# A change to a kernel

A Trainium2 kernel in raw Bass. Each change is traced through the code before it is run; then its result is given, and at the end why.

## The inputs

From the reference program:

~~~python
kernel_name = 'mk_macaron_d1_jaxref_r8_e4ce5d'
~~~

The reference program's inputs, by name, type and shape:

~~~text
L0_attn_x: float32 [2, 512, 256]
L0_attn_ln1_g: float32 [256]
L0_attn_ln1_b: float32 [256]
L0_attn_ln2_g: float32 [256]
L0_attn_ln2_b: float32 [256]
L0_attn_tm_decay: float32 [256]
L0_attn_tm_first: float32 [256]
L0_attn_tm_mk: float32 [1, 1, 256]
L0_attn_tm_mv: float32 [1, 1, 256]
L0_attn_tm_mr: float32 [1, 1, 256]
L0_attn_Wk: float32 [256, 256]
L0_attn_Wv: float32 [256, 256]
L0_attn_Wr: float32 [256, 256]
L0_attn_Wo: float32 [256, 256]
L0_attn_cm_mk: float32 [1, 1, 256]
L0_attn_cm_mr: float32 [1, 1, 256]
L0_attn_Wkey: float32 [1024, 256]
L0_attn_Wval: float32 [256, 1024]
L0_attn_Wcr: float32 [256, 256]
L0_ffn_router_w: float32 [8, 256]
L0_ffn_shared_gate: float32 [176, 256]
L0_ffn_shared_up: float32 [176, 256]
L0_ffn_shared_down: float32 [256, 176]
L0_ffn_w_gate: float32 [8, 176, 256]
L0_ffn_w_up: float32 [8, 176, 256]
L0_ffn_w_down: float32 [8, 256, 176]
~~~

## The kernel

This version passes the check below. Parts that the changes do not touch are left out, as marked.

~~~python
from contextlib import ExitStack
import concourse.bass as bass
import numpy as np
from concourse import mybir
B, S, H = 2, 512, 256
E, I, TOPK = 8, 176, 2
FF = 4 * H
P = 128
T = S // P
KH = H // P
EC = E * I // P
RUN = P // E
SC = 3
TAIL = I - P
HALF = P // 2
ROUTER_AT = TAIL
QUAD = 32
QUAD_AT = ROUTER_AT // QUAD * QUAD
MC = FF // P
SLOTS = 4
LN_OF_PASS = [0, 1, 6, 7]
LN_OF_MIX = [2, 4]
LN_OF_CHAN = [3, 5]
BLOCK_OF_LN = [0, 1, 0, 0, 1, 1, 0, 1]
EPS = 1e-5
NO_HISTORY = -1e38
ACT_NORMS = {1: (1, 3), 2: (1, 3), 6: (1, 3), 7: (1, 3)}
FILL = 6
G1, B1, G2, B2, FIRST, MIX_R, MIX_K, MIX_V, CMIX_K, CMIX_R = range(10)
NVEC = 10
def ring_steps():
    def experts(j, lo, hi):
        return [("expert", j, c) for c in range(lo, hi)]
    def shared(j, s):
        return [("shared", j, s)]
    def mix(w, b):
        return [(w, b, 0)]
    def key(b, lo, hi):
        return [("key", b, i) for i in range(lo, hi)]
# ... lines 40 to 47 left out
RING = ring_steps()
STEP = {step: n for n, step in enumerate(RING)}
ACT_READS = {"shared": 1, "expert": 1, "r": 2, "k": 0, "v": 0, "key": 2}
DVE_READS = {"shared": 1, "expert": 1, "r": 0, "k": 2, "v": 2, "key": 2}
def act_reads(n):
    return sum(ACT_READS[kind] + (kind == "shared" and i == 0) for kind, _, i in RING[:n + 1])
def dve_reads(n):
    return sum(DVE_READS[kind] for kind, _, _ in RING[:n + 1])
def act_normed(q, t):
    return sum(n < q or u <= t for n, tiles in ACT_NORMS.items() if n <= q for u in tiles)
def dve_normed(q, t):
    return T * q + t + 1 - act_normed(q, t)
def offsets_made(q, h):
    return sum(2 for n in range(q) if n in ACT_NORMS or n in LN_OF_PASS) + h + 1
def macaron_kernel(nc, x_d, expert_gu_d, expert_down_d, shared_gu_d, shared_down_d,
                   rkv_d, wo_d, cr_d, key_d, val_d, vec_d, ident_d, out_d):
    f32, f32r, bf16 = mybir.dt.float32, mybir.dt.float32r, mybir.dt.bfloat16
    ALU, ACT, AX = mybir.AluOpType, mybir.ActivationFunctionType, mybir.AxisListType
    ctx = ExitStack()
    with ctx:
        def sb(name, shape, dt=f32):
            return ctx.enter_context(nc.sbuf_tensor(name, shape, dt))
        def sem(name):
            return ctx.enter_context(nc.semaphore(name))
# ... lines 72 to 91 left out
        X = sb("X", [P, B, T, H])
# ... lines 93 to 120 left out
        comb_all = sb("comb_all", [P, B, S], bf16)
# ... lines 122 to 132 left out
        cr_in = e2_inv
        logitsT = delta[:, 0, :]
        sig_f = cr_in
        shared_down = e2[:, 0, 0:2 * H]
        shared_tail = [silu_hi[:, 2 * b, :] for b in range(B)]
        shared_main_hi = [silu_hi[:, 2 * b + 1, :] for b in range(B)]
        shared_main_lo = [silu_lo[:, 2 * b + 1, :] for b in range(B)]
        key_in = e2
        sig_cr = inner[:, 3:7, :].rearrange("p c s -> p (c s)").bitcast(f32).rearrange("p (t h) -> p t h", h=H)
        sig_key = inner[:, EC - 4:EC, :].rearrange("p c s -> p (c s)").bitcast(f32).rearrange("p (n s) -> p n s", s=S)
        rwkv = ww_rel
        inner_first = mixed[:].rearrange("p w k s -> p (w k s)").bitcast(bf16)[:, 0:EC * S].rearrange("p (c s) -> p c s", s=S)
        inner_of = [inner_first, inner]
        bank = [ctx.enter_context(nc.psum_tensor(f"bank{n}", [P, S], f32)) for n in range(8)]
        OUT, TR = 4, 6
        SPREAD = (OUT + 1, TR + 1)
        def ring_bank(n, side):
            return bank[2 * side + n % 2]
        def tok(n, t):
            return bank[n + t // 2][:, (t % 2) * H:(t % 2 + 1) * H]
        def out_tok(j, t):
            return tok(TR, 0) if (j, t) == (3, 3) else tok(OUT, t)
        def pair_of(buf, q):
            return buf[:, 2 * q:2 * q + 2, :].rearrange("p t h -> p (t h)")
        x0_loaded = [sem(f"x0_loaded{h}") for h in range(2)]
        x1_loaded = sem("x1_loaded")
        ident_loaded = sem("ident_loaded")
        vec_loaded = sem("vec_loaded")
        shared_loaded = sem("shared_loaded")
        shared_down_loaded = sem("shared_down_loaded")
        GROUPS = [(0, 2), (2, 5), (5, 8), (8, 11)]
# ... lines 164 to 178 left out
        actT_lo_ready = sem("actT_lo_ready")
# ... lines 180 to 183 left out
        comb_ready = sem("comb_ready")
# ... lines 185 to 196 left out
        y_ready = sem("y_ready")
# ... lines 198 to 201 left out
        actT_bf_ready = sem("actT_bf_ready")
# ... lines 203 to 206 left out
        comb_all_ready = sem("comb_all_ready")
# ... lines 208 to 221 left out
        residual_scale_ready = sem("residual_scale_ready")
# ... lines 223 to 226 left out
        x12_ready = sem("x12_ready")
# ... lines 228 to 238 left out
        def x_half(b, h):
            return x_d[b].rearrange("(t p) h -> p t h", p=P)[:, 2 * h:2 * h + 2, :]
# ... lines 241 to 263 left out
        def _(pool):
            g = nc.gpsimd
            def inv_std(q, halves=range(2)):
                for h in halves:
                    tiles = slice(2 * h, 2 * h + 2)
                    pool.wait_ge(var_ready, 2 * q + h + 1)
                    g.tensor_tensor(rstd[:, q, 0, tiles], var_eps[:, q, 0, tiles], minus_half[:, tiles],
                                    ALU.pow).then_inc(rstd_ready, 1)
                    if q:
                        residual_scalars(q, h)
                if q == 0:
                    for h in halves:
                        residual_scalars(q, h)
                if q in LN_OF_MIX:
                    g.tensor_tensor(rstd[:, q, 1, :], var_eps[:, q, 1, :], minus_half[:, :],
                                    ALU.pow).then_inc(inner_rstd_ready, 1)
            def residual_scalars(q, h):
                tiles = slice(2 * h, 2 * h + 2)
                if q in ACT_NORMS or q in LN_OF_PASS:
                    pool.wait_ge(rstd_ready, 2 * q + h + 1)
                    g.tensor_tensor(mean_rstd[:, q, tiles], mv[:, q, tiles, 0], rstd[:, q, 0, tiles],
                                    ALU.mult).then_inc(mean_rstd_ready, 1)
                    pool.wait_ge(mean_rstd_ready, offsets_made(q, h))
                    g.tensor_scalar(neg_mean_rstd[:, q, tiles], mean_rstd[:, q, tiles], -1.0, None,
                                    ALU.mult).then_inc(offset_made, 1)
                if q in LN_OF_PASS:
                    j = LN_OF_PASS.index(q)
                    g.tensor_scalar(residual_scale[:, j, tiles], rstd[:, q, 0, tiles], 0.5, 1.0,
                                    ALU.mult, ALU.add).then_inc(residual_scale_ready, 1)
                    g.tensor_scalar(residual_offset[:, j, tiles], mean_rstd[:, q, tiles], -0.5, None,
                                    ALU.mult).then_inc(residual_scale_ready, 1)
            def split_key_weights(n):
                kh, kl = (w[:, :, :].rearrange("p k m -> p (k m)") for w in (key_hi, key_lo))
                cols = slice(n * S, (n + 1) * S)
                pool.wait_ge(key_w_hi_ready, n + 1)
                g.tensor_tensor(kl[:, cols], key_stage[:, cols], kh[:, cols].bitcast(f32),
                                ALU.subtract).then_inc(key_w_lo_ready, 1)
            def split_value_weights(n):
                pool.wait_ge(val_hi_ready, 1)
                vh, vl = (w[:, :, :].rearrange("p m h -> p (m h)") for w in (val_hi, val_lo))
                cols = slice(n * S, (n + 1) * S)
                g.tensor_tensor(vl[:, cols], val_stage[:, cols], vh[:, cols].bitcast(f32),
                                ALU.subtract).then_inc(val_lo_ready, 1)
            def split_shared(j, s):
                if s == 0:
                    if j == 0:
                        pool.wait_ge(shared_down_lo_ready, 1)
                    if j == 1:
                        pool.wait_ge(key_w_lo_ready, 1)
                    if j == 2:
                        pool.wait_ge(x12_ready, 2)
                    if j == 3:
                        pool.wait_ge(shared_inner_lo_ready, 2 * 3)
                pool.wait_ge(shared_inner_hi_ready, 2 * j + s + 1)
                rows = slice(HALF, P) if s == 0 else slice(0, P)
                hi = (shared_main_hi if s else shared_tail)[j % 2][rows, :]
                lo = (shared_main_lo if s else shared_tail)[j % 2][rows, :]
                g.tensor_tensor(lo, sig_f[rows, s, :], hi.bitcast(f32), ALU.subtract).then_inc(shared_inner_lo_ready, 1)
                if s == 0:
                    pool.wait_ge(shared_inner_lo_ready, 2 * j + 1)
            def r_over_b(b):
                for k in range(KH):
                    pool.wait_ge(e2_ready, 4 * b + 2 * k + 2)
                    g.tensor_tensor(e2_inv[:, k, :], e2_inv[:, k, :], sig_r[:, k, :], ALU.mult).then_inc(gain_ready, 1)
            def add_x1(b):
                pool.wait_ge(normed_ready, dve_normed(LN_OF_CHAN[b], T - 1))
                g.tensor_tensor(X2[:, b], X1[:, b], X2[:, b], ALU.add).then_inc(x12_ready, 1)
            def add_channel_mix(b):
                for q in range(2):
                    pool.wait_ge(y_ready, 2 * b + q + 1)
                    pool.wait_ge(x12_ready, b + 1)
                    g.tensor_tensor(pair_of(X[:, b], q), pair_of(sig_cr, q), pair_of(X2[:, b], q),
                                    ALU.add).then_inc(chan_done, 1)
            g.memset(minus_half[:, :], -0.5).then_inc(half_ready, 1)
            def load_gate_up(n):
                lo, hi = GROUPS[n]
                g.dma_start(expert_gu[:, lo:hi].rearrange("p c g k m -> p (c g k m)"),
                            expert_gu_d[:, lo:hi].rearrange("p c g k m -> p (c g k m)")).then_inc(gu_loaded[n], 16)
            load_gate_up(0)
            load_gate_up(1)
            pool.wait_ge(half_ready, 1)
            inv_std(0)
            load_gate_up(2)
            load_gate_up(3)
            g.dma_start(expert_down[:, :, :], expert_down_d).then_inc(down_loaded, 16)
            inv_std(1)
            pool.wait_ge(comb_ready, 1)
            pool.wait_ge(shared_down_hi_ready, 1)
            g.tensor_tensor(shared_down_lo[:].rearrange("p s h -> p (s h)"), shared_down,
                            shared_down_hi[:].rearrange("p s h -> p (s h)").bitcast(f32),
# ... lines 354 to 358 left out
            split_shared(1, 1)
            pool.wait_ge(comb_ready, 2)
            split_key_weights(1)
            inv_std(2)
            pool.wait_ge(mixed_ready, 3 * KH)
            split_value_weights(0)
            split_value_weights(1)
            r_over_b(0)
            pool.wait_ge(rwkv_ready, KH)
            split_key_weights(2)
            inv_std(3)
            pool.wait_ge(key_in_lo_ready, KH)
            split_key_weights(3)
            add_x1(0)
            inv_std(4)
            pool.wait_ge(mixed_ready, 6 * KH)
            split_value_weights(2)
            split_value_weights(3)
            r_over_b(1)
            inv_std(5)
            add_channel_mix(0)
            inv_std(6)
            add_x1(1)
            split_shared(2, 0)
            add_channel_mix(1)
            inv_std(7)
            split_shared(2, 1)
            split_shared(3, 0)
            split_shared(3, 1)
        @block.scalar
        def _(act):
            a = nc.scalar.activation
            def filled(n, side):
                act.wait_ge(ring_filled, 2 * n + side + 1)
            def copy_actT(j):
                for k in range(KH):
                    act.wait_ge(transposed, KH * LN_OF_PASS[j] + k + 1)
                    a(actT_bf[:, j % 2, k, :], bank[TR + k][:, :], ACT.Copy).then_inc(actT_bf_ready, 1)
                for k in range(KH):
                    a(actT_hi[:, j % 2, k, :], bank[TR + k][:, :], ACT.Copy).then_inc(actT_copied, 1)
            def copy_first():
                act.wait_ge(transposed, 1)
                a(actT_bf[:, 0, 0, :], bank[TR][:, :], ACT.Copy).then_inc(actT_bf_ready, 1)
                a(actT_hi[:, 0, 0, :], bank[TR][:, :], ACT.Copy).then_inc(actT_copied, 1)
                act.wait_ge(first_bf_ready, 1)
                a(actT_hi[:, 0, 1, :], bank[TR + 1][:, :], ACT.Copy).then_inc(actT_copied, 1)
            def copy_hi(j, k):
                act.wait_ge(transposed, KH * LN_OF_PASS[j] + k + 1)
                a(actT_hi[:, j % 2, k, :], bank[TR + k][:, :], ACT.Copy).then_inc(actT_copied, 1)
            def copy_bf(j, k):
                act.wait_ge(actT_lo_ready, KH * j + k + 1)
                a(actT_bf[:, j % 2, k, :], bank[TR + k][:, :], ACT.Copy).then_inc(actT_bf_ready, 1)
            def copy_hT(i, gain, offset, chunks=range(KH)):
                for k in chunks:
                    act.wait_ge(transposed, KH * (i + 2) + k + 1)
                    if i in (1, 3):
                        act.wait_ge(mixed_ready, 3 * (i + 1))
                    if i == 2:
                        act.wait_ge(cr_in_ready, KH)
                    a(hT[:, k, 1:S + 1], bank[TR + k][:, :], ACT.Identity, bias=vec[:, offset, k:k + 1],
                      scale=vec[:, gain, k:k + 1]).then_inc(hT_copied, 1)
            def keep_inner_norm(q):
                b = BLOCK_OF_LN[q]
                act.wait_ge(key_w_lo_ready, 2 if b == 0 else 4)
                act.wait_ge(offset_ready, b + 1)
                for t in range(T):
                    a(X2[:, b, t, :], X1[:, b, t, :], ACT.Identity, bias=offset[:, b, t:t + 1],
                      scale=rstd[:, q, 1, t:t + 1]).then_inc(n2_ready, 1)
            def norm_tile(q, src, t):
                b = BLOCK_OF_LN[q]
                act.wait_ge(offset_made, offsets_made(q, t // 2))
                a(normed[:, b, t, :], src[:, b, t, :], ACT.Identity, bias=neg_mean_rstd[:, q, t:t + 1],
                  scale=rstd[:, q, 0, t:t + 1]).then_inc(act_normed_ready, 1)
            def half_residual(j, tiles=range(T)):
                b = j % 2
                for t in tiles:
                    q = LN_OF_PASS[j]
                    act.wait_ge(normed_ready, dve_normed(q, t))
                    if q in ACT_NORMS:
                        act.wait_ge(act_normed_ready, act_normed(q, t))
                    act.wait_ge(residual_scale_ready, 4 * j + 2 * (t // 2) + 2)
                    a(X[:, b, t, :], X[:, b, t, :], ACT.Identity, bias=residual_offset[:, j, t:t + 1],
                      scale=residual_scale[:, j, t:t + 1]).then_inc(half_residual_ready, 1)
            def exp_logits(j):
                act.wait_ge(shift_ready, j + 1)
                a(sig_neg[:, j % 2], shifted[:, j % 2], ACT.Sigmoid, scale=-1.0)
                a(weight[:, j % 2], shifted[:, j % 2], ACT.Sigmoid).then_inc(exp_ready, 1)
            def copy_comb(j):
                act.wait_ge(comb_spread, j + 1)
                if j >= 2:
                    act.wait_ge(inner_ready, (j - 1) * EC)
                a(comb_all[:, j % 2, :], bank[SPREAD[j % 2]][:, :].bitcast(bf16)[:, 0:S], ACT.Copy).then_inc(comb_all_ready, 1)
            def sigmoid_used(n):
                if n >= 2:
                    act.wait_ge(dve_read_ring, dve_reads(n - 2))
            def expert(j, c):
                n = STEP["expert", j, c]
                filled(n, 0)
                sigmoid_used(n)
                a(sig_bf[:, n % 2, :], ring_bank(n, 0)[:, :], ACT.Sigmoid).then_inc(act_read_ring, 1)
            def shared(j, s):
                n = STEP["shared", j, s]
                filled(n, 0)
                if j:
                    act.wait_ge(shared_inner_lo_ready, 2 * j - 1 + s)
                if s == 0:
                    a(logitsT[QUAD_AT:QUAD_AT + QUAD, :], ring_bank(n, 1)[QUAD_AT:QUAD_AT + QUAD, :],
                      ACT.Copy).then_inc(act_read_ring, 1)
                    a(sig_f[HALF:P, s, :], ring_bank(n, 1)[0:HALF, :], ACT.Sigmoid).then_inc(act_read_ring, 1)
                else:
                    a(sig_f[:, s, :], ring_bank(n, 0)[:, :], ACT.Sigmoid).then_inc(act_read_ring, 1)
            def round_shared(j, s):
                n = STEP["shared", j, s]
                act.wait_ge(dve_read_ring, dve_reads(n))
                if s == 0:
                    a(shared_tail[j % 2][HALF:P, :], sig_f[HALF:P, s, :], ACT.Copy)
                    a(shared_tail[j % 2][0:HALF, :], sig_f[HALF:P, s, :], ACT.Copy).then_inc(shared_inner_hi_ready, 1)
                else:
                    a(shared_main_hi[j % 2], sig_f[:, s, :], ACT.Copy).then_inc(shared_inner_hi_ready, 1)
            def r_sigmoid(b):
                n = STEP["r", b, 0]
                if b:
                    act.wait_ge(gain_ready, KH * b)
                for k in range(KH):
                    filled(n, k)
                    a(sig_r[:, k, :], ring_bank(n, k)[:, :], ACT.Sigmoid).then_inc(act_read_ring, 1)
            def load_exp_table(b):
                a(table_probe[:, b:b + 1], vec[:, G1, 0:1], ACT.Exp)
            def k_exp(b):
                n = STEP["k", b, 0]
                if b == 0:
                    act.wait_ge(shared_inner_lo_ready, 4)
                for k in range(KH):
                    act.wait_ge(dve_read_ring, dve_reads(n) - KH + k + 1)
                    a(e2[:, k, :], ww_rel[:, k, :], ACT.Exp).then_inc(e2_ready, 1)
                    a(e2_inv[:, k, :], ww_rel[:, k, :], ACT.Exp, scale=-1.0).then_inc(e2_ready, 1)
            def cr_sigmoid(b):
                for q in range(2):
                    act.wait_ge(cr_made, 2 * b + q + 1)
                    if b:
                        act.wait_ge(chan_done, 2 * b)
                    a(pair_of(sig_cr, q), bank[TR + q][:, :], ACT.Sigmoid).then_inc(sig_cr_ready, 1)
            def round_key_in(b):
                for k in range(KH):
                    act.wait_ge(key_in_ready, KH * b + k + 1)
                    a(actT_hi[:, b, k, :], key_in[:, k, :], ACT.Copy).then_inc(key_in_hi_ready, 1)
            def key(b, i):
                n = STEP["key", b, i]
                if (b, i) > (0, 0):
                    act.wait_ge(silu_lo_ready, b * MC + 2 * i)
                for side in range(2):
                    m = 2 * i + side
                    filled(n, side)
                    a(sig_key[:, m % 2, :], ring_bank(n, side)[:, :], ACT.Sigmoid).then_inc(act_read_ring, 1)
                for side in range(2):
                    m = 2 * i + side
                    act.wait_ge(dve_read_ring, dve_reads(n) - 1 + side)
                    a(silu_hi[:, m % SLOTS, :], sig_key[:, side, :], ACT.Copy).then_inc(silu_hi_ready, 1)
            def round_key_weights(n):
                act.wait_ge(key_loaded, 16)
                cols = slice(n * S, (n + 1) * S)
                a(key_hi[:].rearrange("p k m -> p (k m)")[:, cols], key_stage[:, cols], ACT.Copy).then_inc(key_w_hi_ready, 1)
            act.dma_start(ident[:, :], ident_d).then_inc(ident_loaded, 16)
            act.dma_start(vec[:, :, :], vec_d).then_inc(vec_loaded, 16)
            act.wait_ge(consts_ready, 2)
            a(sig_neg[:, 0, 0, 0:1], hT[:, 0, 0:1], ACT.Sigmoid)
            def experts(j, lo, hi):
                for c in range(lo, hi):
                    expert(j, c)
            copy_first()
            experts(0, 0, 2)
            act.wait_ge(shared_down_loaded, 16)
            a(shared_down_hi[:].rearrange("p s h -> p (s h)"), shared_down, ACT.Copy).then_inc(shared_down_hi_ready, 1)
            shared(0, 0)
            experts(0, 2, 4)
# ... lines 534 to 571 left out
            act.wait_ge(val_loaded, 16)
            a(val_hi[:].rearrange("p m h -> p (m h)"), val_stage[:, :], ACT.Copy).then_inc(val_hi_ready, 1)
            r_sigmoid(0)
            expert(1, 7)
# ... lines 576 to 589 left out
            k_exp(1)
            key(0, 2)
            key(0, 3)
            copy_hT(3, G2, B2)
            round_key_in(1)
            key(1, 0)
            cr_sigmoid(1)
            norm_tile(6, X, 1)
            norm_tile(6, X, 3)
            key(1, 1)
            key(1, 2)
            copy_actT(2)
            key(1, 3)
            shared(2, 0)
            expert(2, 0)
            exp_logits(2)
            round_shared(2, 0)
            expert(2, 1)
            shared(2, 1)
            expert(2, 2)
            round_shared(2, 1)
            half_residual(2)
            expert(2, 3)
            copy_comb(2)
            experts(2, 4, 6)
            norm_tile(7, X, 1)
            expert(2, 6)
            norm_tile(7, X, 3)
            expert(2, 7)
            copy_hi(3, 0)
            expert(2, 8)
            copy_hi(3, 1)
            expert(2, 9)
            copy_bf(3, 0)
            expert(2, 10)
            copy_bf(3, 1)
            shared(3, 0)
            round_shared(3, 0)
            shared(3, 1)
            exp_logits(3)
            round_shared(3, 1)
            half_residual(3)
            copy_comb(3)
            experts(3, 0, EC)
        @block.vector
        def _(dve):
            v = nc.vector
            def filled(n, side):
                dve.wait_ge(ring_filled, 2 * n + side + 1)
            PARTS = 9
            def take_stats(q, src, tiles=range(T)):
                b = BLOCK_OF_LN[q]
                for t in tiles:
                    v.bn_stats(stats[:, q, t, :], src[:, b, t, :]).then_inc(bn_done, 1)
                for t in tiles:
                    dve.wait_ge(bn_done, T * q + t + 1)
                    v.bn_aggr(mv[:, q, t, :], stats[:, q, t, :]).then_inc(aggr_done, 1)
            def finish_half(q, h):
                tiles = slice(2 * h, 2 * h + 2)
                dve.wait_ge(aggr_done, T * q + 2 * h + 2)
                var = mv[:, q, tiles, 1]
                if q in LN_OF_MIX:
                    v.tensor_scalar(var_eps[:, q, 1, tiles], var, EPS, None, ALU.add)
                    v.tensor_scalar(var_eps[:, q, 0, tiles], var, 1.0 + EPS, EPS * EPS,
                                    ALU.mult, ALU.add).then_inc(var_ready, 1)
                else:
                    v.tensor_scalar(var_eps[:, q, 0, tiles], var, EPS, None, ALU.add).then_inc(var_ready, 1)
            def norm_half(q, src, h):
                b = BLOCK_OF_LN[q]
                dve.wait_ge(rstd_ready, 2 * q + h + 1)
                for t in (2 * h, 2 * h + 1):
                    if t in ACT_NORMS.get(q, ()):
                        continue
                    v.tensor_scalar(normed[:, b, t, :], src[:, b, t, :], mv[:, q, t, 0:1], rstd[:, q, 0, t:t + 1],
                                    ALU.subtract, ALU.mult).then_inc(normed_ready, 1)
            def norm(q, src):
                for h in range(2):
                    norm_half(q, src, h)
            def inner_offset(q):
                dve.wait_ge(inner_rstd_ready, LN_OF_MIX.index(q) + 1)
                v.scalar_tensor_tensor(offset[:, BLOCK_OF_LN[q], :], mv[:, q, :, 0], -1.0, rstd[:, q, 1, :],
                                       ALU.mult, ALU.mult).then_inc(offset_ready, 1)
            def split_actT(j, chunks=range(KH)):
                for k in chunks:
                    dve.wait_ge(actT_copied, KH * j + k + 1)
                    v.tensor_tensor(actT_lo[:, j % 2, k, :], bank[TR + k][:, :],
                                    actT_hi[:, j % 2, k, :].bitcast(f32), ALU.subtract).then_inc(actT_lo_ready, 1)
            def shift_logits(j):
                b = j % 2
                dve.wait_ge(logits_made, j + 1)
                at = ROUTER_AT - QUAD_AT
                logits = bank[TR][:, 0:T * QUAD].rearrange("p (t q) -> p t q", q=QUAD)[:, :, at:at + E]
                v.tensor_reduce(row_max[:, b, :], logits, AX.X, ALU.max).then_inc(max_ready, 1)
                dve.wait_ge(max_ready, j + 1)
                v.tensor_tensor(shifted[:, b], logits, row_max[:, b, :].unsqueeze(2).broadcast_to([P, T, E]),
                                ALU.subtract).then_inc(shift_ready, 1)
            def combine_weights(j, lo, hi):
                b = j % 2
                w = weight[:, b]
                for part in range(lo, hi):
                    if part == 0:
                        dve.wait_ge(exp_ready, j + 1)
                        v.reciprocal(sig_neg[:, b], sig_neg[:, b]).then_inc(soft_step, 1)
                        continue
                    dve.wait_ge(soft_step, (PARTS - 1) * j + part)
                    if part == 1:
                        v.tensor_tensor(w, w, sig_neg[:, b], ALU.mult).then_inc(soft_step, 1)
                    if part == 2:
                        v.tensor_reduce(row_sum[:, b, :], w, AX.X, ALU.add).then_inc(soft_step, 1)
                    if part == 3:
                        v.reciprocal(row_inv[:, b, :], row_sum[:, b, :]).then_inc(soft_step, 1)
                    if part == 4:
                        v.tensor_tensor(w, w, row_inv[:, b, :].unsqueeze(2).broadcast_to([P, T, E]),
                                        ALU.mult).then_inc(soft_step, 1)
                    if part == 5:
                        for t in range(T):
                            last = v.max(top[:, t, :], w[:, t, :])
                        last.then_inc(soft_step, 1)
                    if part == 6:
                        v.memset(top[:, :, TOPK:E], -1.0).then_inc(soft_step, 1)
                    if part == 7:
                        for t in range(T):
                            last = v.match_replace(rest[:, t, :], top[:, t, :], weight_row[:, b, t, :], 0.0)
                        last.then_inc(soft_step, 1)
                    if part == 8:
                        if j:
                            dve.wait_ge(comb_spread, j)
                        v.tensor_tensor(comb[:, :, :, :], w.unsqueeze(3).broadcast_to([P, T, E, RUN]),
                                        rest[:, :, 0:E].unsqueeze(3).broadcast_to([P, T, E, RUN]), ALU.subtract).then_inc(comb_ready, 1)
            def expert(j, c):
                n = STEP["expert", j, c]
                dve.wait_ge(act_read_ring, act_reads(n))
                filled(n, 1)
                v.tensor_tensor(inner_of[j % 2][:, c, :], sig_bf[:, n % 2, :], ring_bank(n, 1)[:, :],
                                ALU.mult).then_inc(dve_read_ring, 1)
            def shared(j, s):
                n = STEP["shared", j, s]
                dve.wait_ge(act_read_ring, act_reads(n))
                filled(n, 1)
                rows = slice(HALF, P) if s == 0 else slice(0, P)
                v.tensor_tensor(sig_f[rows, s, :], sig_f[rows, s, :], ring_bank(n, 1)[rows, :],
                                ALU.mult).then_inc(dve_read_ring, 1)
            def times_comb(j, lo, hi):
                dve.wait_ge(comb_all_ready, j + 1)
                dve.wait_ge(dve_read_ring, dve_reads(STEP["expert", j, hi - 1]))
                v.tensor_tensor(inner_of[j % 2][:, lo:hi, :], inner_of[j % 2][:, lo:hi, :],
                                comb_all[:, j % 2, :].unsqueeze(1).broadcast_to([P, hi - lo, S]),
                                ALU.mult).then_inc(inner_ready, hi - lo)
            def finish_ffn(j, q, stats=True):
                b = j % 2
                dve.wait_ge(down_made, 2 * j + q + 1)
                dve.wait_ge(half_residual_ready, T * j + 2 * q + 2)
                v.scalar_tensor_tensor(pair_of(X1[:, b], q), bank[OUT + q][:, :], 0.5,
                                       pair_of(X[:, b], q), ALU.mult, ALU.add).then_inc(ffn_done, 1)
                if j < 2 and stats:
                    ffn_stats(j, q)
            def ffn_stats(j, q):
                dve.wait_ge(ffn_done, 2 * j + q + 1)
                take_stats(LN_OF_MIX[j], X1, (2 * q, 2 * q + 1))
                finish_half(LN_OF_MIX[j], q)
            deltas = [0]
            def take_delta(chunks=range(KH)):
                for k in chunks:
                    deltas[0] += 1
                    dve.wait_ge(hT_copied, deltas[0])
                    v.tensor_tensor(delta[:, k, :], hT[:, k, 1:S + 1], hT[:, k, 0:S], ALU.subtract).then_inc(delta_ready, 1)
            def mix_into(dst, m, k):
                return v.scalar_tensor_tensor(dst, delta[:, k, :], vec[:, m, k:k + 1], hT[:, k, 0:S], ALU.mult, ALU.add)
            def mix(b, w):
                if b:
                    dve.wait_ge(ring_filled, 2 * STEP["rkv"[w], b - 1, 0] + 2)
                for k in range(KH):
                    dve.wait_ge(delta_ready, KH * 2 * b + k + 1)
                    mix_into(mixed[:, w, k, :], (MIX_R, MIX_K, MIX_V)[w], k).then_inc(mixed_ready, 1)
            def key_part(b):
                n = STEP["k", b, 0]
                if b == 0:
                    dve.wait_ge(consts_ready, 5)
                if b:
                    dve.wait_ge(wo_made, 2 * b)
                for k in range(KH):
                    filled(n, k)
                    v.tensor_scalar(ww_rel[:, k, :], ring_bank(n, k)[:, :], first_rel[:, k:k + 1], 0.0,
                                    ALU.add, ALU.min).then_inc(dve_read_ring, 1)
            def wkv_part(b, chunks=range(KH)):
                n = STEP["v", b, 0]
                for k in chunks:
                    filled(n, k)
                    dve.wait_ge(e2_ready, 4 * b + 2 * k + 1)
                    v.tensor_tensor(e2[:, k, :], e2[:, k, :], ring_bank(n, k)[:, :], ALU.mult).then_inc(dve_read_ring, 1)
            def rwkv_part(b, chunks=range(KH)):
                n = STEP["v", b, 0]
                for k in chunks:
                    dve.wait_ge(dve_read_ring, dve_reads(n) - KH + k + 1)
                    dve.wait_ge(gain_ready, KH * b + k + 1)
                    v.tensor_tensor(rwkv[:, k, :], e2[:, k, :], e2_inv[:, k, :], ALU.mult).then_inc(rwkv_ready, 1)
            def add_time_mix(b, q):
                dve.wait_ge(wo_made, 2 * b + q + 1)
                dve.wait_ge(n2_ready, T * (b + 1))
                v.tensor_tensor(pair_of(X2[:, b], q), bank[TR + q][:, :], pair_of(X2[:, b], q),
                                ALU.add).then_inc(x2_ready, 1)
                dve.wait_ge(x2_ready, 2 * b + q + 1)
                take_stats(LN_OF_CHAN[b], X2, (2 * q, 2 * q + 1))
                finish_half(LN_OF_CHAN[b], q)
            def mix_key(b):
                for k in range(KH):
                    dve.wait_ge(delta_ready, KH * (2 * b + 1) + k + 1)
                    mix_into(key_in[:, k, :], CMIX_K, k).then_inc(key_in_ready, 1)
            def mix_cr(b):
                if b:
                    dve.wait_ge(cr_made, 2 * b)
                for k in range(KH):
                    dve.wait_ge(delta_ready, KH * (2 * b + 1) + k + 1)
                    mix_into(cr_in[:, k, :], CMIX_R, k).then_inc(cr_in_ready, 1)
            def split_key_in(b):
                for k in range(KH):
                    dve.wait_ge(key_in_hi_ready, KH * b + k + 1)
                    v.tensor_tensor(actT_lo[:, b, k, :], key_in[:, k, :], actT_hi[:, b, k, :].bitcast(f32),
                                    ALU.subtract).then_inc(key_in_lo_ready, 1)
            def key_silu(b, i, split=True):
                n = STEP["key", b, i]
                for side in range(2):
                    m = 2 * i + side
                    dve.wait_ge(act_read_ring, act_reads(n) - 1 + side)
                    b0, i0 = (b, i - SLOTS // 2) if i >= SLOTS // 2 else (b - 1, i + SLOTS // 2)
                    if b0 >= 0 and i0 == MC // 2 - 1:
                        dve.wait_ge(val_made, 2 * b0 + 2)
                    elif b0 >= 0:
                        dve.wait_ge(val_step, (MC // 2 - 1) * b0 + i0 + 1)
                    v.tensor_tensor(sig_key[:, side, :], sig_key[:, side, :], ring_bank(n, side)[:, :],
                                    ALU.mult).then_inc(dve_read_ring, 1)
                if split:
                    split_silu(b, i)
            def split_silu(b, i):
                for side in range(2):
                    m = 2 * i + side
                    dve.wait_ge(silu_hi_ready, b * MC + m + 1)
                    v.tensor_tensor(silu_lo[:, m % SLOTS, :], sig_key[:, side, :],
                                    silu_hi[:, m % SLOTS, :].bitcast(f32), ALU.subtract).then_inc(silu_lo_ready, 1)
            def gate_value(b, q):
                dve.wait_ge(val_made, 2 * b + q + 1)
                dve.wait_ge(sig_cr_ready, 2 * b + q + 1)
                s = pair_of(sig_cr, q)
                v.tensor_tensor(s, s, bank[OUT + q][:, :], ALU.mult).then_inc(y_ready, 1)
            def finish_chan(b, q):
                dve.wait_ge(chan_done, 2 * b + q + 1)
                take_stats(LN_OF_PASS[2 + b], X, (2 * q, 2 * q + 1))
                finish_half(LN_OF_PASS[2 + b], q)
            def finish_tile(j, t):
                b = j % 2
                dve.wait_ge(down_made, 2 * j + t)
                dve.wait_ge(half_residual_ready, T * j + t + 1)
                v.scalar_tensor_tensor(X1[:, b, t, :], out_tok(j, t), 0.5, X[:, b, t, :], ALU.mult, ALU.add).then_inc(ffn_done, 1)
            def experts(j, lo, hi):
                for c in range(lo, hi):
                    expert(j, c)
# ... lines 846 to 854 left out
            dve.wait_ge(transposed, KH)
            v.tensor_copy(actT_bf[:, 0, 1, :], bank[TR + 1][:, :]).then_inc(first_bf_ready, 1)
            dve.wait_ge(shared_loaded, 16)
            v.tensor_copy(shared_gu_hi[:].rearrange("p s k m -> p (s k m)"), shared_gu).then_inc(shared_hi_ready, 1)
# ... lines 859 to 953 left out
            mix_cr(1)
            mix_key(1)
            split_key_in(1)
            gate_value(0, 0)
            gate_value(0, 1)
            key_silu(1, 0)
            finish_chan(0, 0)
            finish_chan(0, 1)
            norm(6, X)
            key_silu(1, 1)
            key_silu(1, 2)
            split_actT(2)
            key_silu(1, 3)
            shared(2, 0)
            expert(2, 0)
            shift_logits(2)
            combine_weights(2, 0, 4)
            expert(2, 1)
            combine_weights(2, 4, PARTS)
            shared(2, 1)
            expert(2, 2)
            gate_value(1, 0)
            gate_value(1, 1)
            expert(2, 3)
            finish_chan(1, 0)
            expert(2, 4)
            finish_chan(1, 1)
            expert(2, 5)
            norm_half(7, X, 0)
            expert(2, 6)
            norm_half(7, X, 1)
            times_comb(2, 0, 4)
            expert(2, 7)
            split_actT(3, [0])
            expert(2, 8)
            split_actT(3, [1])
            expert(2, 9)
            times_comb(2, 4, 8)
            expert(2, 10)
            shared(3, 0)
            times_comb(2, 8, EC)
            shared(3, 1)
            shift_logits(3)
            combine_weights(3, 0, PARTS)
            finish_ffn(2, 0)
            finish_ffn(2, 1)
            experts(3, 0, 4)
            times_comb(3, 0, 3)
            experts(3, 4, 7)
            times_comb(3, 3, 6)
            experts(3, 7, 10)
            times_comb(3, 6, 9)
            expert(3, 10)
            times_comb(3, 9, EC)
            finish_ffn(3, 0)
            finish_tile(3, 2)
            finish_tile(3, 3)
        @block.tensor
        def _(pe):
# ... lines 1013 to 1031 left out
            def transpose_ln(q):
                b = BLOCK_OF_LN[q]
                if q in (1, 2, 7):
                    pe.wait_ge(shift_ready, {1: 1, 2: 2, 7: 3}[q])
                    if q == 2:
                        pe.wait_ge(comb_all_ready, 2)
                if q in (3, 5):
                    pe.wait_ge(x2_ready, q - 1)
                if q in (4, 6):
                    pe.wait_ge(sig_cr_ready, q - 2)
                for k in range(KH):
                    for t in range(T):
                        if k == 0:
                            pe.wait_ge(normed_ready, dve_normed(q, t))
                            if q in ACT_NORMS:
                                pe.wait_ge(act_normed_ready, act_normed(q, t))
                        last = nc.tensor.transpose(bank[TR + k][:, t * P:(t + 1) * P],
                                                   normed[:, b, t, k * P:(k + 1) * P], ident[:, :])
                    last.then_inc(transposed, 1)
            def transpose_logits(j):
                rows = slice(QUAD_AT, QUAD_AT + QUAD)
                pe.wait_ge(act_read_ring, act_reads(STEP["shared", j, 0]) - 1)
                pe.wait_ge(actT_lo_ready, KH * (j + 1))
                pe.wait_ge(actT_bf_ready, KH * (j + 1) - 1)
                for t in range(T):
                    last = nc.tensor.transpose(bank[TR][:, t * QUAD:(t + 1) * QUAD], logitsT[rows, t * P:(t + 1) * P],
                                               ident[rows, rows])
                last.then_inc(logits_made, 1)
            def spread_comb(j):
                pe.wait_ge(comb_ready, j + 1)
                if j == 2:
                    pe.wait_ge(y_ready, 2 * B)
                spread = bank[SPREAD[j % 2]][:, :].bitcast(bf16)
                for t in range(T):
                    last = nc.tensor.transpose(spread[:, t * P:(t + 1) * P],
                                               comb[:, t].rearrange("p e c -> p (e c)"), ident_bf[:, :])
                last.then_inc(comb_spread, 1)
            def split_product(out, w_hi, w_lo, x_hi, x_lo):
                for k in range(KH):
                    for i, (w, x) in enumerate(((w_hi, x_hi), (w_hi, x_lo), (w_lo, x_hi))):
                        last = mm(out, w(k), x(k), start=(k == 0 and i == 0), stop=(k == KH - 1 and i == 2))
                return last
            def expert(j, c):
                n = STEP["expert", j, c]
                if j == 0 and c in [lo for lo, _ in GROUPS]:
                    pe.wait_ge(gu_loaded[[lo for lo, _ in GROUPS].index(c)], 16)
                pe.wait_ge(actT_bf_ready, KH * (j + 1) - 1)
                for side in range(2):
                    ring_free(n, side)
                    for k in range(KH):
                        if n == 0 and k == 1:
                            pe.wait_ge(first_bf_ready, 1)
                        last = mm(ring_bank(n, side)[:, :], expert_gu[:, c, side, k, :], actT_bf[:, j % 2, k, :],
                                  start=(k == 0), stop=(k == KH - 1))
                    last.then_inc(ring_filled, 1)
            def shared(j, s):
                n = STEP["shared", j, s]
                pe.wait_ge(actT_lo_ready, KH * (j + 1))
                for side in range(2) if s else [1]:
                    ring_free(n, side)
                    chunk = 1 + side if s else 0
                    split_product(ring_bank(n, side)[:, :],
                                  lambda k: shared_gu_hi[:, chunk, k, :], lambda k: shared_gu_lo[:, chunk, k, :],
                                  lambda k: actT_hi[:, j % 2, k, :], lambda k: actT_lo[:, j % 2, k, :],
                                  ).then_inc(ring_filled, 1 if s else 2)
            def down_shared(j):
                if j in (1, 3):
                    pe.wait_ge(ffn_done, 2 * j)
                if j == 2:
                    pe.wait_ge(y_ready, 2 * B)
                if j == 0:
                    pe.wait_ge(shared_down_lo_ready, 1)
                pe.wait_ge(shared_inner_lo_ready, 2 * j + 2)
                b = j % 2
                terms = [(shared_main_hi[b], shared_down_hi[:, 1, :]), (shared_main_hi[b], shared_down_lo[:, 1, :]),
                         (shared_main_lo[b], shared_down_hi[:, 1, :]),
                         (shared_tail[b], shared_down_hi[:, 0, :]), (shared_tail[b], shared_down_lo[:, 0, :])]
                for t in range(T):
                    for n, (x, w) in enumerate(terms):
                        mm(out_tok(j, t), x[:, t * P:(t + 1) * P], w,
                           start=((t % 2 == 0 or (j, t) == (3, 3)) and n == 0), stop=False,
                           skip_group_check=True)
            def down(j, q):
                for t in (2 * q, 2 * q + 1):
                    down_tile(j, t)
            def down_tile(j, t):
                if j == 0 and t == 0:
                    pe.wait_ge(down_loaded, 16)
                for c in range(EC):
                    if t == 0:
                        pe.wait_ge(inner_ready, j * EC + c + 1)
                    last = mm(out_tok(j, t), inner_of[j % 2][:, c, t * P:(t + 1) * P], expert_down[:, c, :], start=False,
                              stop=(c == EC - 1), skip_group_check=True)
                if t % 2 or (j, t) == (3, 2):
                    last.then_inc(down_made, 1)
# ... lines 1127 to 1139 left out
            def project_out(b):
                if b == 0:
                    pe.wait_ge(wo_loaded, 16)
                pe.wait_ge(rwkv_ready, KH * (b + 1))
                pe.wait_ge(hT_copied, KH * (2 * b + 1))
                for t in range(T):
                    for k in range(KH):
                        last = mm(tok(TR, t), rwkv[:, k, t * P:(t + 1) * P], wo_w[:, k, :],
                                  start=(k == 0), stop=(k == KH - 1))
                    if t % 2:
                        last.then_inc(wo_made, 1)
            def chan_r(b):
                if b == 0:
                    pe.wait_ge(cr_loaded, 16)
                pe.wait_ge(cr_in_ready, KH * (b + 1))
                pe.wait_ge(hT_copied, KH * (2 * b + 2))
                for t in range(T):
                    for k in range(KH):
                        last = mm(tok(TR, t), cr_in[:, k, t * P:(t + 1) * P], cr_w[:, k, :],
                                  start=(k == 0), stop=(k == KH - 1))
                    if t % 2:
                        last.then_inc(cr_made, 1)
            def key(b, i):
                n = STEP["key", b, i]
                if b == 0 and i == 0:
                    pe.wait_ge(key_w_lo_ready, 3)
                if b == 0 and i == 2:
                    pe.wait_ge(key_w_lo_ready, 4)
                pe.wait_ge(key_in_lo_ready, KH * (b + 1))
                for side in range(2):
                    ring_free(n, side)
                    ms = slice((2 * i + side) * P, (2 * i + side + 1) * P)
                    split_product(ring_bank(n, side)[:, :], lambda k: key_hi[:, k, ms], lambda k: key_lo[:, k, ms],
                                  lambda k: actT_hi[:, b, k, :], lambda k: actT_lo[:, b, k, :]).then_inc(ring_filled, 1)
            def value(b, i):
                if b == 0:
                    pe.wait_ge(val_lo_ready, i + 1)
                if i == 0:
                    if b == 0:
                        pe.wait_ge(ffn_done, 4)
                    else:
                        pe.wait_ge(y_ready, 2)
                for q in range(2):
                    for m in (2 * i, 2 * i + 1):
                        if q == 0:
                            pe.wait_ge(silu_lo_ready, b * MC + m + 1)
                        for t in (2 * q, 2 * q + 1):
                            x_hi, x_lo = (x[:, m % SLOTS, t * P:(t + 1) * P] for x in (silu_hi, silu_lo))
                            for n, (x, w) in enumerate(((x_hi, val_hi), (x_hi, val_lo), (x_lo, val_hi))):
                                last = mm(tok(OUT, t), x, w[:, m, :], start=(m == 0 and t % 2 == 0 and n == 0),
                                          stop=(m == MC - 1 and n == 2), skip_group_check=True)
                    if i == MC // 2 - 1:
                        last.then_inc(val_made, 1)
                    elif q == 1:
                        last.then_inc(val_step, 1)
            def experts(j, lo, hi):
                for c in range(lo, hi):
                    expert(j, c)
# ... lines 1198 to 1248 left out
            key(0, 3)
            value(0, 2)
            transpose_ln(5)
            value(0, 3)
            chan_r(1)
            key(1, 0)
            key(1, 1)
            value(1, 0)
            key(1, 2)
            transpose_ln(6)
            key(1, 3)
            value(1, 1)
            value(1, 2)
            shared(2, 0)
            expert(2, 0)
            transpose_logits(2)
            expert(2, 1)
            shared(2, 1)
            expert(2, 2)
            value(1, 3)
            expert(2, 3)
            spread_comb(2)
            experts(2, 4, 8)
            transpose_ln(7)
            experts(2, 8, EC)
            shared(3, 0)
            shared(3, 1)
            transpose_logits(3)
            down_shared(2)
            down(2, 0)
            down_tile(2, 2)
            spread_comb(3)
            down_tile(2, 3)
            experts(3, 0, EC)
            down_shared(3)
            down(3, 0)
            down(3, 1)
def _channels_first(w):
    w = np.ascontiguousarray(w.T)
    return np.ascontiguousarray(w.reshape(w.shape[0] // P, P, w.shape[1]).transpose(1, 0, 2))
def kernel(**inputs):
    import concourse.bacc as bacc
    from concourse.bass_utils import run_bass_kernel_spmd
    a = {n.removeprefix("L0_"): np.asarray(v) for n, v in inputs.items()}
# ... lines 1293 to 1323 left out
    args = [nc.dram_tensor(n, v.shape, mybir.dt.from_np(v.dtype), kind="ExternalInput").ap() for n, v in arrays.items()]
    args.append(nc.dram_tensor("result", (B, S, H), mybir.dt.float32, kind="ExternalOutput").ap())
# ... lines 1326 to 1329 left out
~~~

## The check

Each version is built for the chip and then run in the instruction-level simulator with its race detector on. The run must end, and the outputs must be finite and agree with the reference within bounds. A version can fail by a data race, a semaphore race, a deadlock, NaN or inf, wrong values, a read of memory that it has not written, or a refusal by the build. The simulator fills memory that was never written with NaN and refuses most reads of bytes that still belong to an earlier tile.

## Change 1, to the kernel above

~~~diff
--- before.py
+++ after.py
@@ -145,7 +145,7 @@
         inner_of = [inner_first, inner]
         bank = [ctx.enter_context(nc.psum_tensor(f"bank{n}", [P, S], f32)) for n in range(8)]
         OUT, TR = 4, 6
-        SPREAD = (OUT + 1, TR + 1)
+        SPREAD = (OUT + 1, TR + 1, TR + 1, TR + 1)
         def ring_bank(n, side):
             return bank[2 * side + n % 2]
         def tok(n, t):
@@ -311,7 +311,7 @@
                     if j == 1:
                         pool.wait_ge(key_w_lo_ready, 1)
                     if j == 2:
-                        pool.wait_ge(x12_ready, 2)
+                        pool.wait_ge(residual_scale_ready, 16)
                     if j == 3:
                         pool.wait_ge(shared_inner_lo_ready, 2 * 3)
                 pool.wait_ge(shared_inner_hi_ready, 2 * j + s + 1)
@@ -379,10 +379,11 @@
             add_channel_mix(0)
             inv_std(6)
             add_x1(1)
-            split_shared(2, 0)
             add_channel_mix(1)
             inv_std(7)
+            split_shared(2, 0)
             split_shared(2, 1)
+            pool.wait_ge(comb_ready, 4)
             split_shared(3, 0)
             split_shared(3, 1)
         @block.scalar
@@ -447,7 +448,7 @@
                 act.wait_ge(comb_spread, j + 1)
                 if j >= 2:
                     act.wait_ge(inner_ready, (j - 1) * EC)
-                a(comb_all[:, j % 2, :], bank[SPREAD[j % 2]][:, :].bitcast(bf16)[:, 0:S], ACT.Copy).then_inc(comb_all_ready, 1)
+                a(comb_all[:, j % 2, :], bank[SPREAD[j]][:, :].bitcast(bf16)[:, 0:S], ACT.Copy).then_inc(comb_all_ready, 1)
             def sigmoid_used(n):
                 if n >= 2:
                     act.wait_ge(dve_read_ring, dve_reads(n - 2))
@@ -602,31 +603,31 @@
             key(1, 3)
             shared(2, 0)
             expert(2, 0)
-            exp_logits(2)
             round_shared(2, 0)
             expert(2, 1)
+            exp_logits(2)
             shared(2, 1)
             expert(2, 2)
+            norm_tile(7, X, 1)
+            expert(2, 3)
+            norm_tile(7, X, 3)
             round_shared(2, 1)
-            half_residual(2)
-            expert(2, 3)
+            experts(2, 4, 6)
+            copy_hi(3, 0)
+            expert(2, 6)
+            copy_hi(3, 1)
+            expert(2, 7)
+            copy_bf(3, 0)
+            expert(2, 8)
+            copy_bf(3, 1)
+            experts(2, 9, EC)
+            half_residual(2, [0, 1])
             copy_comb(2)
-            experts(2, 4, 6)
-            norm_tile(7, X, 1)
-            expert(2, 6)
-            norm_tile(7, X, 3)
-            expert(2, 7)
-            copy_hi(3, 0)
-            expert(2, 8)
-            copy_hi(3, 1)
-            expert(2, 9)
-            copy_bf(3, 0)
-            expert(2, 10)
-            copy_bf(3, 1)
             shared(3, 0)
             round_shared(3, 0)
+            half_residual(2, [2, 3])
+            exp_logits(3)
             shared(3, 1)
-            exp_logits(3)
             round_shared(3, 1)
             half_residual(3)
             copy_comb(3)
@@ -966,34 +967,34 @@
             key_silu(1, 3)
             shared(2, 0)
             expert(2, 0)
-            shift_logits(2)
-            combine_weights(2, 0, 4)
-            expert(2, 1)
-            combine_weights(2, 4, PARTS)
-            shared(2, 1)
-            expert(2, 2)
             gate_value(1, 0)
             gate_value(1, 1)
+            shift_logits(2)
+            expert(2, 1)
+            finish_chan(1, 0)
+            finish_chan(1, 1)
+            shared(2, 1)
+            combine_weights(2, 0, 4)
+            expert(2, 2)
+            norm_half(7, X, 0)
             expert(2, 3)
-            finish_chan(1, 0)
-            expert(2, 4)
-            finish_chan(1, 1)
-            expert(2, 5)
-            norm_half(7, X, 0)
+            norm_half(7, X, 1)
+            experts(2, 4, 6)
+            combine_weights(2, 4, 6)
             expert(2, 6)
-            norm_half(7, X, 1)
+            split_actT(3, [0])
+            expert(2, 7)
+            split_actT(3, [1])
+            expert(2, 8)
+            combine_weights(2, 6, 8)
+            experts(2, 9, EC)
+            combine_weights(2, 8, PARTS)
             times_comb(2, 0, 4)
-            expert(2, 7)
-            split_actT(3, [0])
-            expert(2, 8)
-            split_actT(3, [1])
-            expert(2, 9)
+            shared(3, 0)
             times_comb(2, 4, 8)
-            expert(2, 10)
-            shared(3, 0)
             times_comb(2, 8, EC)
+            shift_logits(3)
             shared(3, 1)
-            shift_logits(3)
             combine_weights(3, 0, PARTS)
             finish_ffn(2, 0)
             finish_ffn(2, 1)
@@ -1060,8 +1061,11 @@
             def spread_comb(j):
                 pe.wait_ge(comb_ready, j + 1)
                 if j == 2:
-                    pe.wait_ge(y_ready, 2 * B)
-                spread = bank[SPREAD[j % 2]][:, :].bitcast(bf16)
+                    pe.wait_ge(actT_lo_ready, KH * 4)
+                    pe.wait_ge(actT_bf_ready, KH * 4)
+                if j == 3:
+                    pe.wait_ge(comb_all_ready, j)
+                spread = bank[SPREAD[j]][:, :].bitcast(bf16)
                 for t in range(T):
                     last = nc.tensor.transpose(spread[:, t * P:(t + 1) * P],
                                                comb[:, t].rearrange("p e c -> p (e c)"), ident_bf[:, :])
@@ -1261,20 +1265,18 @@
             value(1, 2)
             shared(2, 0)
             expert(2, 0)
+            value(1, 3)
             transpose_logits(2)
             expert(2, 1)
             shared(2, 1)
-            expert(2, 2)
-            value(1, 3)
-            expert(2, 3)
+            experts(2, 2, 6)
+            transpose_ln(7)
+            experts(2, 6, EC)
+            shared(3, 0)
             spread_comb(2)
-            experts(2, 4, 8)
-            transpose_ln(7)
-            experts(2, 8, EC)
-            shared(3, 0)
+            down_shared(2)
+            transpose_logits(3)
             shared(3, 1)
-            transpose_logits(3)
-            down_shared(2)
             down(2, 0)
             down_tile(2, 2)
             spread_comb(3)
~~~

### Trace

1. The hunks in order.
- `SPREAD` grows from two to four entries: j=0 bank 5, j=1 bank 7, j=2 bank 7 (was 5), j=3 bank 7.
- Pool, `split_shared`, j=2: `x12_ready` >= 2 becomes `residual_scale_ready` >= 16.
- Pool program: `split_shared(2, 0)` moves behind `inv_std(7)`, and a wait `comb_ready` >= 4 precedes `split_shared(3, 0)`.
- ACT `copy_comb` indexes `SPREAD[j]`.
- ACT program for passes 2 and 3: `exp_logits`, `norm_tile(7, ...)`, `copy_hi`, `copy_bf`, `half_residual(2)` and `copy_comb(2)` move.
- DVE program: `gate_value(1, *)`, `finish_chan(1, *)`, `norm_half(7, ...)`, `combine_weights(2)` parts, `split_actT(3)` and `times_comb(2)` move.
- PE `spread_comb`: for j=2, `y_ready` >= 4 is replaced by `actT_lo_ready` >= `KH * 4` and `actT_bf_ready` >= `KH * 4`. For j=3, `comb_all_ready` >= 3 is added.
- PE program: `value(1, 3)` earlier, `transpose_ln(7)` after `expert(2, 5)`, `spread_comb(2)` after `shared(3, 0)`, `down_shared(2)` before `transpose_logits(3)`.

2. Does the ring order still agree on the three engines? `ring_steps` and `ring_free` are left out in part. PE issues shared(2,0), expert(2,0), expert(2,1), shared(2,1), expert(2,2..10), shared(3,0), shared(3,1), as before. ACT and DVE issue the same sequence around the moved work. The step numbers used by `act_reads` and `dve_reads` therefore still fit.

3. Can the Pool move stall anything? `inv_std(7)` needs `var_ready` 15 and 16, from DVE `finish_chan(1, 0)` and `(1, 1)`. These need `chan_done` 3 and 4 from `add_channel_mix(1)`, which needs `y_ready` 3 and 4 from `gate_value(1, *)`. That needs `val_made` 3 and 4 from PE `value(1, 3)`, now right after `expert(2, 0)`. Its input `silu_lo_ready` 16 comes from `key_silu(1, 3)`, earlier on DVE. The chain runs. `residual_scale_ready` gains 4 per pass, 16 over four passes; the last comes in `inv_std(7)`, just ahead of the wait.

4. ACT `shared(3, 0)` waits `shared_inner_lo_ready` >= 2*3-1 = 5 and `shared(3, 1)` waits for 6. Both come from `split_shared(2, 0)` and `(2, 1)`, before the new `comb_ready` >= 4. That fourth `comb_ready` comes from `combine_weights(3, 0, PARTS)`, which needs `shared(3, 1)` and `comb_spread` 3, not `split_shared(3, 0)`. No cycle is formed by this wait.

5. Does the earlier rounding overwrite value operands? `shared_tail[0]` is `silu_hi` slot 0 and `shared_main_hi[0]` is slot 1. `value(1, 3)` reads m=6,7, slots 2 and 3. Slots 0 and 1 were last read by `value(1, 2)`, before `shared(2, 0)` on PE. The Trainium skill's TensorE page says matmuls complete in program order, so `ring_filled` of `shared(2, 0)`, through the DVE read wait, covers them.

6. Softmax of pass 2: PE `transpose_logits(2)` writes bank 6 after `value(1, 3)`. DVE `shift_logits(2)` reads it and raises `shift_ready` to 3. ACT `exp_logits(2)` follows `expert(2, 1)`, and DVE issues the shift before its `expert(2, 1)`. DVE `combine_weights(2, 0, 4)` sits after `shared(2, 1)`; ACT issues `exp_logits(2)` before `shared(2, 1)`. No mutual wait.

7. `transpose_ln(7)` waits `shift_ready` 3, so the reads of bank 6 are over. It needs `normed_ready` up to `dve_normed(7, 3)` and eight ACT tiles. DVE makes tiles 0 and 2 around `expert(2, 3)`, ACT tiles 1 and 3 around the same step, both before expert(2, 4). PE has filled ring steps through expert(2, 5). The transposes run and `transposed` reaches 15 and 16.

8. ACT `copy_hi(3, 0)`, `copy_hi(3, 1)` read banks 6 and 7. DVE `split_actT(3, [0])` and `[1]` follow `actT_copied` 7 and 8, and raise `actT_lo_ready` to 7 and 8. ACT `copy_bf(3, 0)` and `(3, 1)` wait for exactly those values. PE `shared(3, 0)` waits `actT_lo_ready` >= 8, which is met.

9. Now `spread_comb(2)`: `pe.wait_ge(actT_bf_ready, KH * 4)`, which is 8. How many increments exist? `copy_first()` increments `actT_bf_ready` once, for k=0. The k=1 copy of pass 0 is on DVE: `v.tensor_copy(actT_bf[:, 0, 1, :], bank[TR + 1][:, :]).then_inc(first_bf_ready, 1)`, which raises a different semaphore. Pass 2 gives two by `copy_actT(2)`. Pass 3 gives two by `copy_bf(3, 0)` and `copy_bf(3, 1)`. Pass 1 is in left-out lines.

10. Can pass 1 give three? It has KH = 2 chunks, and both helpers that serve it raise one per chunk. The consumers confirm this: `expert` and `transpose_logits` wait `KH * (j + 1) - 1`, that is 1, 3, 5, 7. The constant -1 is the missing increment of `first_bf_ready`, and the extra wait in `expert` at `n == 0 and k == 1` covers that chunk. The semaphore therefore ends at 1+2+2+2 = 7. `actT_lo_ready`, in contrast, really reaches 8, since all four passes raise it twice. The new bf wait asks for one more than is produced.

11. Might a later instruction supply the eighth? ACT after `copy_bf(3, 1)` has experts, `half_residual`, `copy_comb`, `shared`, `round_shared` and `exp_logits`; none raises `actT_bf_ready`. DVE has no printed increment of it. Nothing outstanding can satisfy the wait.

12. What follows: PE stops in `spread_comb(2)` ahead of all its transposes. `comb_spread` stays 2, so ACT stays in `copy_comb(2)` at `comb_spread` >= 3, and DVE stays in `times_comb(2, 0, 4)` at `comb_all_ready` >= 3. Pool waits for `shared_inner_hi_ready` or `comb_ready` 4. No output of the last passes is made.

13. The remaining places. Bank 7 under `spread_comb(2)` was last read by `split_actT(3, [1])` and `copy_bf(3, 1)`; the lo count alone does not order the latter, and for the bf wait a value of 7 would have matched. `spread_comb(3)` waits `comb_all_ready` 3, the read of bank 7 by `copy_comb(2)`. `down_shared(2)` waits `y_ready` 4 before writing banks 4 and 5. `transpose_logits(3)` writes bank 6 after `actT_lo_ready` 8 and `actT_bf_ready` 7; the copies of bank 6 precede those counts.

14. Weighing: the moves before `spread_comb(2)` show no printed race or missing operand. The wait for 8 on a semaphore that ends at 7 is met on every schedule, and stops PE before the new use of bank 7. The residual doubt is an unprinted increment, which the `- 1` in the printed waits speaks against. The forecast is a hang.

Verdict before the run: it deadlocks (chance of passing: 4 in 100).

### Result

The version deadlocked.

~~~text
DeadlockException: Deadlock detected!
simulate(): machine quiescent with 13 timeline(s) still parked — deadlock:
  Core 0: PE is stuck at I-2540 (Matmult, kernel.py:1070): actT_bf_ready (Sem148) is 7 and must be >= 8. Everything found on this core that adds to it has run; ACT I-621 (Activation, kernel.py:411) is the last in program order.
  Core 0: SP is stuck at I-66 (DMACopy, kernel.py:260): ffn_done (Sem134) is 4 and must be >= 5. DVE I-1421 (TensorScalarPtr, kernel.py:743) would add 1, but comes 29 instructions after I-1376, where DVE is stuck; 4 more instructions would add to it.
  Core 0: PL is stuck at I-243 (EventSemaphore, just before kernel.py:321): comb_ready (Sem130) is 3 and must be >= 4. DVE I-1418 (TensorTensor, kernel.py:718) would add 1, but comes 27 instructions after I-1376, where DVE is stuck.
  Core 0: DVE is stuck at I-1376 (EventSemaphore, just before kernel.py:736): comb_all_ready (Sem153) is 2 and must be >= 3. ACT I-638 (Activation, kernel.py:451) would add 1, but comes 1 instruction after I-637, where ACT is stuck; 1 more instruction would add to it.
  Core 0: ACT is stuck at I-637 (EventSemaphore, just before kernel.py:451): comb_spread (Sem177) is 2 and must 
~~~

## Trying a fix

Steps 9 and 10 found this: PE I-2540 needs `actT_bf_ready` 8, while it is 7 after its last adder, ACT I-621. The repair is the bound `KH * 4 - 1`, which still covers `copy_bf(3, 1)`, the last read of bank 7. The message is cut at ACT.

~~~diff
--- before.py
+++ after.py
@@ -1063,5 +1063,5 @@
                 if j == 2:
                     pe.wait_ge(actT_lo_ready, KH * 4)
-                    pe.wait_ge(actT_bf_ready, KH * 4)
+                    pe.wait_ge(actT_bf_ready, KH * 4 - 1)
                 if j == 3:
                     pe.wait_ge(comb_all_ready, j)
~~~

The seventh increment comes from `copy_bf(3, 1)`, so PE proceeds and bank 7 is free. `copy_comb(2)`, `times_comb(2, 0, 4)` and both parts of `shared(3, 0)` then follow, and `comb_ready` can reach 4 for Pool and `spread_comb(3)`. The new risk lies behind the old stop: the reordered `down_shared(2)`, `transpose_logits(3)` and Pool splits have not run yet. Their printed waits show no cycle and no unguarded bank, so a pass is likely. Chance of passing: 90 in 100.

The patched version passed the check.

The run confirms that the lowered wait clears, and the check finds no second fault behind it; the patched version was not run on a chip. The patch cures the fault and gives up nothing. Two wordings need correction. "the last read of bank 7" holds only up to the new transposes, since `copy_comb(2)` reads that bank later. "Pool splits have not run yet" is true for pass 3 alone: Pool was parked behind `split_shared(2, 1)`.

## Why change 1 failed

The deciding rule comes from the code and the message: a wait above the sum of the increments never clears. Before the change `spread_comb(2)` wrote bank 5 and waited for `y_ready` at `2 * B`, a count that `gate_value(1, 1)` reaches after its read of that bank. A chip would hang too, since the Trainium skill's page on debugging hangs names unsatisfiable semaphore waits as a cause; not run there.

The trace in hindsight. The forecast of a hang was right. Steps 9 to 11 decided it. Step 10 rested on left-out lines for pass 1, inferring two increments from the printed waits; the final count in the message confirms it. Step 2 rested partly on the unprinted `ring_steps` and `ring_free`. Step 12 left open whether Pool waits for `shared_inner_hi_ready` or `comb_ready`; the message settles it as `comb_ready`. Step 13's remark that a value of 7 would have matched is borne out by the patched version. The findings of steps 3 to 8 over the other moved work agree with that version passing, as the repair changes only this wait.

To carry over. When a new wait is placed on a semaphore that several passes raise, add up, pass by pass, the increments that can run before the wait has to clear, leaving out any chunk that signals another semaphore. The constants in existing waits, such as `KH * (j + 1) - 1`, are a check on that sum.
